# A change to a kernel

A Trainium2 kernel in Tile for eight cores. Each change is traced through the code before it is run; then its result is given, and at the end why.

## The reference

~~~python
import numpy as np
import jax
import jax.numpy as jnp
def _softmax(x, axis=-1):
    return jax.nn.softmax(x, axis=axis)
def _gelu(x):
    return jax.nn.gelu(x, approximate=True)
def _silu(x):
    return jax.nn.silu(x)
def _sigmoid(x):
    return jax.nn.sigmoid(x)
def _layernorm(x, axis=-1, eps=1e-05):
    m = jnp.mean(x, axis=axis, keepdims=True)
    v = jnp.var(x, axis=axis, keepdims=True)
    return (x - m) / jnp.sqrt(v + eps)
def _scatter_add(tgt, idx, src, axis=0):
    return tgt.at[idx].add(src)
def _segment_sum(src, seg, n):
    return jax.ops.segment_sum(src, seg, n)
kernel_name = 'mk_prb_d1_jaxref_r4_4f3c0f'
def setup_float32(seed: int=0):
    np.random.seed(seed)
    _w = jnp.asarray
    def _L0_attn_setup():
        import jax, jax.numpy as jnp
        import numpy as np
        N_HEADS = 16
        MAX_DIST = 64
        key = jax.random.key(0)
        ks = jax.random.split(key, 7)
        B, S, D = (16, 128, 256)
        hd = D // N_HEADS
        num_rel = 2 * MAX_DIST + 1
        s = 0.02
        return {'x': jax.random.normal(ks[0], (B, S, D), dtype=jnp.float32), 'Wq': jax.random.normal(ks[1], (D, D), dtype=jnp.float32) * s, 'Wk': jax.random.normal(ks[2], (D, D), dtype=jnp.float32) * s, 'Wv': jax.random.normal(ks[3], (D, D), dtype=jnp.float32) * s, 'Eq': jax.random.normal(ks[4], (num_rel, hd), dtype=jnp.float32) * s, 'Ek': jax.random.normal(ks[5], (num_rel, hd), dtype=jnp.float32) * s, 'Ev': jax.random.normal(ks[6], (num_rel, hd), dtype=jnp.float32) * s}
    _L0_attn_in = _L0_attn_setup()
    def _L0_ffn_setup():
        import jax, jax.numpy as jnp
        import numpy as np
        NUM_EXPERTS = 8
        NUM_SELECTED = 2
        EXPERT_CAPACITY = 128
        NUM_GROUPS = 8
        def _routing(xg, w_router):
            G, T, H = xg.shape
            logits = jnp.einsum('gth,he->gte', xg, w_router)
            probs = jax.nn.softmax(logits, axis=-1)
            _gate, idx = jax.lax.top_k(probs, NUM_SELECTED)
            idx_kt = jnp.swapaxes(idx, 1, 2).reshape(G, -1)
            expert_mask = jax.nn.one_hot(idx_kt, NUM_EXPERTS, dtype=jnp.int32)
            priority = jnp.cumsum(expert_mask, axis=1) * expert_mask - 1
            priority = priority.reshape(G, NUM_SELECTED, T, NUM_EXPERTS)
            priority = jnp.swapaxes(priority, 1, 2).max(axis=2)
            dispatch = jax.nn.one_hot(priority, EXPERT_CAPACITY, dtype=xg.dtype)
            combine = probs[..., None] * dispatch
            return (dispatch, combine)
        key = jax.random.key(0)
        k1, k2, k3, k4 = jax.random.split(key, 4)
        B, S, H, F = (8, 512, 256, 1024)
        return {'x': jax.random.normal(k1, (B, S, H), jnp.float32), 'w_router': jax.random.normal(k2, (H, NUM_EXPERTS), jnp.float32) * 0.02, 'wi': jax.random.normal(k3, (NUM_EXPERTS, H, F), jnp.float32) * 0.02, 'wo': jax.random.normal(k4, (NUM_EXPERTS, F, H), jnp.float32) * 0.02}
    _L0_ffn_in = _L0_ffn_setup()
    _d = {'L0_attn_x': _L0_attn_in['x'], 'L0_attn_Wq': _L0_attn_in['Wq'], 'L0_attn_Wk': _L0_attn_in['Wk'], 'L0_attn_Wv': _L0_attn_in['Wv'], 'L0_attn_Eq': _L0_attn_in['Eq'], 'L0_attn_Ek': _L0_attn_in['Ek'], 'L0_attn_Ev': _L0_attn_in['Ev'], 'L0_ffn_w_router': _L0_ffn_in['w_router'], 'L0_ffn_wi': _L0_ffn_in['wi'], 'L0_ffn_wo': _L0_ffn_in['wo']}
    _x0 = _d['L0_attn_x']
    _d['L0_attn_x'] = jax.random.normal(jax.random.fold_in(jax.random.key(0), 1), (8, 1024, 256), dtype=_x0.dtype)
    del _x0
    return _d
def reference_float32(L0_attn_x, L0_attn_Wq, L0_attn_Wk, L0_attn_Wv, L0_attn_Eq, L0_attn_Ek, L0_attn_Ev, L0_ffn_w_router, L0_ffn_wi, L0_ffn_wo):
    def _L0_attn_ref(x, Wq, Wk, Wv, Eq, Ek, Ev):
        import jax, jax.numpy as jnp
        import numpy as np
        N_HEADS = 16
        MAX_DIST = 64
        B, S, D = x.shape
        H = N_HEADS
        hd = D // H
        r = jnp.arange(S)
        rel = jnp.clip(r[:, None] - r[None, :], -MAX_DIST, MAX_DIST) + MAX_DIST
        def proj(W):
            return jnp.einsum('bsd,de->bse', x, W).reshape(B, S, H, hd).transpose(0, 2, 1, 3)
        q, k, v = (proj(Wq), proj(Wk), proj(Wv))
        a_q = Eq[rel]
        a_k = Ek[rel]
        a_v = Ev[rel]
        content = jnp.einsum('bhld,bhmd->bhlm', q, k)
        rel_k = jnp.einsum('bhld,lmd->bhlm', q, a_k)
        rel_q = jnp.einsum('bhmd,lmd->bhlm', k, a_q)
        pos_pos = jnp.einsum('lmd,lmd->lm', a_q, a_k)
        scale = 1.0 / hd ** 0.5
        logits = (content + rel_k + rel_q + pos_pos) * scale
        attn = jax.nn.softmax(logits, axis=-1)
        out = jnp.einsum('bhlm,bhmd->bhld', attn, v) + jnp.einsum('bhlm,lmd->bhld', attn, a_v)
        return out.transpose(0, 2, 1, 3).reshape(B, S, D)
    def _L0_ffn_ref(x, w_router, wi, wo):
        import jax, jax.numpy as jnp
        import numpy as np
        NUM_EXPERTS = 8
        NUM_SELECTED = 2
        EXPERT_CAPACITY = 128
        NUM_GROUPS = 8
        def _routing(xg, w_router):
            G, T, H = xg.shape
            logits = jnp.einsum('gth,he->gte', xg, w_router)
            probs = jax.nn.softmax(logits, axis=-1)
            _gate, idx = jax.lax.top_k(probs, NUM_SELECTED)
            idx_kt = jnp.swapaxes(idx, 1, 2).reshape(G, -1)
            expert_mask = jax.nn.one_hot(idx_kt, NUM_EXPERTS, dtype=jnp.int32)
            priority = jnp.cumsum(expert_mask, axis=1) * expert_mask - 1
            priority = priority.reshape(G, NUM_SELECTED, T, NUM_EXPERTS)
            priority = jnp.swapaxes(priority, 1, 2).max(axis=2)
            dispatch = jax.nn.one_hot(priority, EXPERT_CAPACITY, dtype=xg.dtype)
            combine = probs[..., None] * dispatch
            return (dispatch, combine)
        B, S, H = x.shape
        T = B * S // NUM_GROUPS
        xg = x.reshape(NUM_GROUPS, T, H)
        dispatch, combine = _routing(xg, w_router)
        expert_in = jnp.einsum('gth,gtec->gech', xg, dispatch)
        h = jax.nn.gelu(jnp.einsum('gech,ehf->gecf', expert_in, wi))
        expert_out = jnp.einsum('gecf,efh->gech', h, wo)
        out = jnp.einsum('gech,gtec->gth', expert_out, combine)
        return out.reshape(B, S, H)
    x = L0_attn_x
    xn = _layernorm(x, axis=-1)
    x = x + _L0_attn_ref(xn, L0_attn_Wq, L0_attn_Wk, L0_attn_Wv, L0_attn_Eq, L0_attn_Ek, L0_attn_Ev) + _L0_ffn_ref(xn, L0_ffn_w_router, L0_ffn_wi, L0_ffn_wo)
    return x
_drawn_inputs = setup_float32
def setup_float32(seed=0):
    import zlib
    import numpy as np
    out = dict(_drawn_inputs(seed))
    spreads = {}
    factors = {'L0_attn_Wq': 8.0,
     'L0_attn_Wk': 8.0,
     'L0_attn_Wv': 5.299,
     'L0_attn_Eq': 8.0,
     'L0_attn_Ek': 8.0,
     'L0_attn_Ev': 3.396,
     'L0_ffn_w_router': 2.834,
     'L0_ffn_wi': 2.693}
    for name, (base, spread) in spreads.items():
        noise = np.random.default_rng([zlib.crc32(name.encode()), seed]).standard_normal(out[name].shape)
        drawn = base * np.exp(spread * noise) if base else spread * noise
        out[name] = jnp.asarray(drawn.astype(out[name].dtype))
    for name, factor in factors.items():
        out[name] = (out[name] * factor).astype(out[name].dtype)
    return out
def setup_inputs():
    return {k: jnp.asarray(v).astype(jnp.bfloat16) for k, v in setup_float32(0).items()}
def reference(**inputs):
    out = reference_float32(**{k: v.astype(jnp.float32) for k, v in inputs.items()})
    return jax.tree.map(lambda v: v.astype(jnp.bfloat16), out)
~~~

## The kernel

This version passes the check below.

~~~python
import concourse.bass as bass
from concourse import mybir
BF = mybir.dt.bfloat16
F32 = mybir.dt.float32
I32 = mybir.dt.int32
U32 = mybir.dt.uint32
ALU = mybir.AluOpType
ACTF = mybir.ActivationFunctionType
AX = mybir.AxisListType
RW = 32 * 192 + 64
def input_shard_spec():
    return {"L0_attn_x": (("core_a", "core_b", "hbm"), None, None)}
def kernel(tc, ins, outs):
    from contextlib import ExitStack
    nc = tc.nc
    V, S, G, PE = nc.vector, nc.scalar, nc.gpsimd, nc.tensor
    x_d = ins["L0_attn_x"]
    out = outs[0]
    def mm(o, lhsT, rhs, start=True, stop=True):
        return PE.matmul(o, lhsT=lhsT, rhs=rhs, start=start, stop=stop, skip_group_check=True)
    scr0 = nc.dram_tensor("scr0", [256, 16], BF, kind="Internal")
    scr1 = nc.dram_tensor("scr1", [256, 16], BF, kind="Internal")
    xbuf = nc.dram_tensor("xbuf", [1024, 256], BF, kind="Internal")
    ebuf = nc.dram_tensor("ebuf", [1024, 256], BF, kind="Internal")
    skw = {(g, s): nc.dram_tensor(f"skw{g}{s}", [128, RW], BF, kind="Internal") for g in range(4) for s in "qk"}
    es = ExitStack()
    with es:
        base = es.enter_context(tc.sbuf_pool(name="base", bufs=1))
        lgp = es.enter_context(tc.psum_pool(name="lgp", bufs=2))
        pop = es.enter_context(tc.psum_pool(name="pop", bufs=1))
        msp = es.enter_context(tc.psum_pool(name="msp", bufs=3))
        def bank(name="mb"):
            return msp.tile([128, 512], F32, name=name, tag="mb")
        mo = ExitStack()
        mpool = mo.enter_context(tc.sbuf_pool(name="mpool", bufs=1, side="right"))
        eo_ = ExitStack()
        early = eo_.enter_context(tc.sbuf_pool(name="early", bufs=1, side="right"))
        xt = base.tile([128, 8, 256], BF, name="xt")
        xv = x_d[0].rearrange("(t p) d -> p t d", p=128)
        for c in range(4):
            nc.sync.dma_start(out=xt[:, 2 * c:2 * c + 2, :], in_=xv[:, 2 * c:2 * c + 2, :])
        Er, Eb = {}, {}
        for nm in ("q", "k", "v"):
            d = ins["L0_attn_E" + nm]
            Er[nm] = early.tile([128, 16], BF, name="Er" + nm)
            nc.scalar.dma_start(out=Er[nm][:], in_=d[0:128, :])
            Eb[nm] = early.tile([128, 2, 16], BF, name="Eb" + nm)
            nc.scalar.dma_start(out=Eb[nm][:, 0, :], in_=d[0:1, :].partition_broadcast(128))
            nc.scalar.dma_start(out=Eb[nm][:, 1, :], in_=d[128:129, :].partition_broadcast(128))
        Er1q = early.tile([128, 16], BF, name="Er1q")
        nc.scalar.dma_start(out=Er1q[:], in_=ins["L0_attn_Eq"][1:129, :])
        Wraw = {}
        for nm in ("q", "k", "v"):
            Wraw[nm] = early.tile([128, 2, 256], BF, name="W" + nm)
            nc.sync.dma_start(out=Wraw[nm][:], in_=ins["L0_attn_W" + nm][:, :].rearrange("(k p) e -> p k e", p=128))
        wr = early.tile([128, 2, 8], BF, name="wr")
        nc.sync.dma_start(out=wr[:], in_=ins["L0_ffn_w_router"][:, :].rearrange("(k p) e -> p k e", p=128))
        ident = base.tile([128, 128], BF, name="ident")
        identL = base.tile([128, 128], BF, name="identL")
        identR = base.tile([128, 128], BF, name="identR")
        ones = base.tile([128, 128], BF, name="ones")
        triu = base.tile([128, 128], BF, name="triu")
        anti = base.tile([128, 128], BF, name="anti")
        iota_e = base.tile([128, 8], F32, name="iota_e")
        mneg = {s: base.tile([128, 128], BF, name="mneg" + s) for s in "qk"}
        V.memset(ones[:], 1.0)
        G.affine_select(out=ident[:], in_=ones[:], pattern=[[-1, 128]], compare_op=ALU.is_equal, fill=0.0,
                        base=0, channel_multiplier=1)
        G.affine_select(out=anti[:], in_=ones[:], pattern=[[1, 128]], compare_op=ALU.is_equal, fill=0.0,
                        base=-127, channel_multiplier=1)
        G.memset(mneg["q"][:], -1.0)
        G.memset(mneg["k"][:], -1.0)
        G.affine_select(out=mneg["q"][:], in_=mneg["q"][:], pattern=[[1, 128]], compare_op=ALU.is_ge, fill=0.0,
                        base=-127, channel_multiplier=1)
        G.affine_select(out=mneg["k"][0:64], in_=mneg["k"][0:64], pattern=[[1, 128]], compare_op=ALU.is_ge, fill=0.0,
                        base=-63, channel_multiplier=1)
        G.affine_select(out=mneg["k"][64:128], in_=mneg["k"][64:128], pattern=[[1, 128]], compare_op=ALU.is_ge,
                        fill=0.0, base=-127, channel_multiplier=1)
        G.affine_select(out=triu[:], in_=ones[:], pattern=[[1, 128]], compare_op=ALU.is_ge, fill=0.0,
                        base=0, channel_multiplier=-1)
        G.iota(iota_e[:], pattern=[[128, 8]], base=0, channel_multiplier=0, allow_small_or_imprecise_dtypes=True)
        V.memset(identL[:], 0.0)
        V.memset(identR[:], 0.0)
        V.tensor_copy(identL[0:64, 0:64], ident[0:64, 0:64])
        V.tensor_copy(identR[64:128, 64:128], ident[64:128, 64:128])
        pidx = base.tile([128, 1], I32, name="pidx")
        pmod = base.tile([128, 1], I32, name="pmod")
        rowc = base.tile([128, 2], F32, name="rowc")
        G.iota(pidx[:], pattern=[[0, 1]], base=0, channel_multiplier=1)
        V.tensor_single_scalar(pmod[:], pidx[:], 31, op=ALU.bitwise_and)
        V.tensor_scalar(rowc[:, 0:1], pmod[:], 17.0, None, op0=ALU.is_equal)
        V.tensor_scalar(rowc[:, 1:2], pmod[:], 16.0, None, op0=ALU.is_equal)
        A = {nm: base.tile([128, 4, 1024], BF, name="A" + nm) for nm in ("q0", "q1", "k0", "k1")}
        Vt = [base.tile([128, 8, 288], BF, name=f"V{i}") for i in range(2)]
        EVT = base.tile([128, 256, 16], BF, name="EVT")
        EVC = base.tile([128, 64, 2, 16], BF, name="EVC")
        OT = base.tile([128, 4, 1024], BF, name="OT")
        OTp = base.tile([128, 4, 1024], BF, name="OTp")
        TK = base.tile([128, 128], BF, name="TK")
        TQ = base.tile([128, 128], BF, name="TQ")
        NB = 2
        bqs = [base.tile([128, 4, 832], BF, name=f"bq{i}") for i in range(NB)]
        bks = [base.tile([128, 4, 832], BF, name=f"bk{i}") for i in range(NB)]
        for b in bks:
            V.memset(b[64:128, :, 0:64], 0.0)
            V.memset(b[0:64, :, 768:832], 0.0)
        pp_ = es.enter_context(tc.sbuf_pool(name="pp_", bufs=3))
        stp = es.enter_context(tc.sbuf_pool(name="stp", bufs=1))
        stgs = [stp.tile([128, 64 + 16 * 192], BF, name=f"stg{i}") for i in range(3)]
        for s_ in stgs:
            V.memset(s_[:, 0:64], 0.0)
            V.memset(s_[:, 64:].rearrange("p (n c) -> p n c", c=192)[:, :, 128:192], 0.0)
        for i in range(2):
            V.memset(Vt[i][:], 1.0)
        st = early.tile([128, 8, 6], F32, name="st")
        mv = early.tile([128, 8, 2], F32, name="mv")
        rstd = early.tile([128, 8], F32, name="rstd")
        nmr = early.tile([128, 8], F32, name="nmr")
        epst = early.tile([128, 1], F32, name="epst")
        V.memset(epst[:], 1e-5)
        for t in range(8):
            V.bn_stats(st[:, t, :], xt[:, t, :])
            V.bn_aggr(mv[:, t, :], st[:, t, :])
        S.activation(rstd[:], mv[:, :, 1], ACTF.Ln, bias=epst[:])
        S.activation(rstd[:], rstd[:], ACTF.Exp, scale=-0.5)
        V.scalar_tensor_tensor(nmr[:], mv[:, :, 0], -1.0, rstd[:], op0=ALU.mult, op1=ALU.mult)
        xh = mpool.tile([128, 8, 256], BF, name="xh")
        xhT = early.tile([128, 2, 1024], BF, name="xhT")
        xlT = early.tile([128, 2, 1024], BF, name="xlT")
        Wp = {}
        for nm in ("q", "k"):
            Wp[nm] = early.tile([128, 2, 16, 32], BF, name="Wp" + nm)
            G.memset(Wp[nm][:], 0.0)
            for k in range(2):
                G.tensor_copy(Wp[nm][:, k, :, 0:16], Wraw[nm][:, k, :].rearrange("p (h d) -> p h d", d=16))
        Dd = {}
        for nm in ("q", "k", "v"):
            Dd[nm] = early.tile([128, 2, 16], BF, name="D" + nm)
            for i in range(2):
                V.tensor_tensor(Dd[nm][:, i, :], Er[nm][:], Eb[nm][:, i, :], op=ALU.subtract)
        Dq1 = early.tile([128, 16], BF, name="Dq1")
        V.tensor_tensor(Dq1[:], Er1q[:], Eb["q"][:, 0, :], op=ALU.subtract)
        ppt = early.tile([128, 2, 16], F32, name="ppt")
        pdf = early.tile([128, 2, 16], F32, name="pdf")
        ppr = early.tile([128, 2], F32, name="ppr")
        V.tensor_tensor(ppt[:, 0, :], Dd["q"][:, 0, :], Dd["k"][:, 0, :], op=ALU.mult)
        for a, nm in enumerate("qk"):
            V.tensor_tensor(pdf[:, a, :], Eb[nm][:, 1, :], Eb[nm][:, 0, :], op=ALU.subtract)
        V.tensor_tensor(ppt[:, 1, :], pdf[:, 0, :], pdf[:, 1, :], op=ALU.mult)
        V.reduce_sum(ppr[:], ppt[:], axis=AX.X)
        V.tensor_tensor(ppr[:, 0:1], ppr[:, 0:1], ppr[:, 1:2], op=ALU.subtract)
        Ds = early.tile([128, 2, 4, 32], BF, name="Ds")
        V.memset(Ds[:], 0.0)
        V.tensor_copy(Ds[:, 0, :, 0:16], Dd["k"][:, 1:2, :].to_broadcast([128, 4, 16]))
        V.tensor_copy(Ds[:, 1, :, 0:16], Dq1[:].unsqueeze(1).to_broadcast([128, 4, 16]))
        V.tensor_copy(Ds[:, 0, :, 17:18], ppr[:, 0:1].unsqueeze(1).to_broadcast([128, 4, 1]))
        for n, (tab, mov) in enumerate(((TK, anti), (TQ, ident))):
            tp = bank("tp")
            mm(tp[:, 0:128], Ds[:, n, :, :], mov[:])
            V.tensor_copy(tab[:], tp[:, 0:128])
        bvec = base.tile([128, 4], F32, name="bvec")
        bp = bank("bp")
        for a, nm in enumerate(("q", "k")):
            ebs = early.tile([128, 2, 4, 32], BF, name="Ebs" + nm)
            V.memset(ebs[:], 0.0)
            for i in range(2):
                V.tensor_copy(ebs[:, i, :, 0:16], Eb[nm][:, i:i + 1, :].to_broadcast([128, 4, 16]))
                mm(bp[:, 2 * a + i:2 * a + i + 1], ebs[0:1, i, :, :], ones[0:1, 0:1])
        for i in range(2):
            V.tensor_tensor(bvec[:, i:i + 1], bp[:, i:i + 1], rowc[:, 0:1], op=ALU.add)
            V.tensor_tensor(bvec[:, 2 + i:3 + i], bp[:, 2 + i:3 + i], rowc[:, 1:2], op=ALU.subtract)
        for t in range(8):
            V.tensor_scalar(xh[:, t, :], xt[:, t, :], mv[:, t, 0:1], rstd[:, t:t + 1], op0=ALU.subtract, op1=ALU.mult)
        ev = 0
        for hf in range(2):
            for k in range(2):
                tp = bank("tp")
                for tt in range(4):
                    t = hf * 4 + tt
                    mm(tp[:, tt * 128:(tt + 1) * 128], xh[:, t, k * 128:(k + 1) * 128], ident[:])
                (S.copy if k else V.tensor_copy)(xhT[:, k, hf * 512:(hf + 1) * 512], tp[:])
        def proj(g):
            for a, nm in enumerate(("k", "q")):
                b0 = 2 if nm == "k" else 0
                for hf in range(2):
                    pj = bank("pj")
                    for k in range(2):
                        mm(pj[:], Wp[nm][:, k, 4 * g:4 * g + 4, :], xhT[:, k, hf * 512:(hf + 1) * 512], k == 0, k == 1)
                    for i in range(2):
                        dst = A[nm + str(i)][:, g, hf * 512:(hf + 1) * 512]
                        bv = bvec[:, b0 + i:b0 + i + 1]
                        if i == 0:
                            S.activation(dst, pj[:], ACTF.Identity, bias=bv)
                        else:
                            V.tensor_scalar(dst, pj[:], bv, None, op0=ALU.add)
        for g in range(4):
            proj(g)
        for t in range(8):
            pj = bank("pj")
            for k in range(2):
                mm(pj[:, 0:256], xhT[:, k, t * 128:(t + 1) * 128], Wraw["v"][:, k, :], k == 0, k == 1)
            for i in range(2):
                V.tensor_tensor(Vt[i][:, t, 0:272].rearrange("p (h d) -> p h d", d=17)[:, :, 0:16],
                                pj[:, 0:256].rearrange("p (h d) -> p h d", d=16),
                                Eb["v"][:, i:i + 1, :].to_broadcast([128, 16, 16]), op=ALU.add)
        def ev_tables():
            zt = early.tile([128, 16], BF, name="zt")
            V.memset(zt[:], 0.0)
            nc.sync.dma_start(out=scr0[0:128, :], in_=zt[:])
            nc.sync.dma_start(out=scr0[128:256, :], in_=Dd["v"][:, 0, :])
            nc.sync.dma_start(out=scr1[0:128, :], in_=Dd["v"][:, 1, :])
            nc.sync.dma_start(out=scr1[128:256, :], in_=zt[:])
            G.memset(EVC[:], 0.0)
            for i, sc in enumerate((scr0[:, :], scr1[:, :])):
                er = early.tile([128, 128, 16], BF, name="er")
                nc.sync.dma_start(out=er[:], in_=bass.AP(tensor=sc.tensor, offset=sc.offset + 16,
                                                         ap=[[16, 128], [16, 128], [1, 16]]))
                for c4 in range(4):
                    tp = bank("tp")
                    mm(tp[:], anti[:], er[:, c4 * 32:c4 * 32 + 32, :])
                    S.copy(EVT[:, i * 128 + c4 * 32:i * 128 + c4 * 32 + 32, :],
                           tp[:].rearrange("p (c d) -> p c d", d=16))
            G.tensor_copy(EVC[64:128, :, 0, :], EVT[64:128, 192:256, :])
            G.tensor_copy(EVC[0:64, :, 1, :], EVT[0:64, 0:64, :])
        idx = mpool.tile([128, 2, 8], U32, name="idx")
        pk = mpool.tile([128, 2, 8], F32, name="pk")
        zx = mpool.tile([128, 256], BF, name="zx")
        V.memset(zx[:], 0.0)
        nc.sync.dma_start(out=xbuf[:, :].rearrange("(p n) d -> p n d", n=8), in_=zx[:].unsqueeze(1).to_broadcast([128, 8, 256]))
        def router():
            for t2 in range(4):
                tp = bank("tp")
                for tt in range(2):
                    t = t2 * 2 + tt
                    xf = early.tile([128, 256], F32, name="xf", bufs=2)
                    xl = early.tile([128, 256], BF, name="xl", bufs=2)
                    G.tensor_scalar(xf[:], xt[:, t, :], mv[:, t, 0:1], rstd[:, t:t + 1],
                                    op0=ALU.subtract, op1=ALU.mult)
                    G.tensor_tensor(xl[:], xf[:], xh[:, t, :], op=ALU.subtract)
                    for k in range(2):
                        mm(tp[:, k * 256 + tt * 128:k * 256 + (tt + 1) * 128], xl[:, k * 128:(k + 1) * 128], ident[:])
                V.tensor_copy(xlT[:, :, t2 * 256:(t2 + 1) * 256], tp[:].rearrange("p (k l) -> p k l", k=2))
            lgs = early.tile([128, 8, 8], F32, name="lgs")
            m8 = early.tile([128, 8, 8], F32, name="m8")
            rp = bank("rp")
            for t in range(8):
                for n, (src, k) in enumerate(((xhT, 0), (xhT, 1), (xlT, 0), (xlT, 1))):
                    mm(rp[:, t * 8:t * 8 + 8], src[:, k, t * 128:(t + 1) * 128], wr[:, k, :], n == 0, n == 3)
            V.tensor_copy(lgs[:], rp[:, 0:64].rearrange("p (t e) -> p t e", e=8))
            for t in range(8):
                V.max(m8[:, t, :], lgs[:, t, :])
            mk = early.tile([128, 2, 8, 8], BF, name="mk")
            for kk in range(2):
                V.tensor_tensor(mk[:, kk], lgs[:], m8[:, :, kk:kk + 1].to_broadcast([128, 8, 8]), op=ALU.is_equal)
            pr = early.tile([128, 8, 8], F32, name="pr")
            ssum = early.tile([128, 8], F32, name="ssum")
            V.tensor_tensor(pr[:], lgs[:], m8[:, :, 0:1].to_broadcast([128, 8, 8]), op=ALU.subtract)
            S.activation(pr[:], pr[:], ACTF.Exp)
            V.reduce_sum(ssum[:], pr[:], axis=AX.X)
            V.reciprocal(ssum[:], ssum[:])
            V.tensor_tensor(pr[:], pr[:], ssum[:].unsqueeze(2).to_broadcast([128, 8, 8]), op=ALU.mult)
            cp = bank("cp")
            mkf = mk[:].rearrange("p k t e -> p (k t) e")
            mm(cp[:, 0:128], triu[:], mk[:].rearrange("p k t e -> p (k t e)"), True, False)
            for s in range(15):
                mm(cp[:, (s + 1) * 8:128], ones[:], mkf[:, s:s + 1, :].to_broadcast([128, 15 - s, 8]), False, s == 14)
            cm = early.tile([128, 3, 2, 8, 8], F32, name="cm")
            rd = early.tile([128, 3, 2, 8], F32, name="rd")
            V.tensor_tensor(cm[:, 0], cp[:, 0:128].rearrange("p (k t e) -> p k t e", k=2, t=8), mk[:], op=ALU.mult)
            for kk in range(2):
                V.tensor_tensor(cm[:, 1, kk], mk[:, kk], iota_e[:].unsqueeze(1).to_broadcast([128, 8, 8]), op=ALU.mult)
                V.tensor_tensor(cm[:, 2, kk], mk[:, kk], pr[:], op=ALU.mult)
            V.reduce_sum(rd[:].rearrange("p a k t -> p (a k t)"), cm[:].rearrange("p a k t e -> p (a k t) e"), axis=AX.X)
            V.tensor_copy(pk[:], rd[:, 2])
            ovf = early.tile([128, 2, 8], F32, name="ovf")
            V.tensor_scalar(ovf[:], rd[:, 0], 128.5, 4096.0, op0=ALU.is_gt, op1=ALU.mult)
            V.scalar_tensor_tensor(ovf[:], rd[:, 0], -1.0, ovf[:], op0=ALU.add, op1=ALU.add)
            V.tensor_tensor(idx[:], ovf[:], rd[:, 1], op=ALU.add)
            for kk in range(2):
                for t in range(8):
                    G.indirect_dma_start(out=xbuf[:, :], out_offset=bass.IndirectOffsetOnAxis(ap=idx[:, kk, t:t + 1], axis=0),
                                         in_=xh[:, t, :], in_offset=None, bounds_check=1023, oob_is_err=False)
        wts = {}
        def load_wi(e):
            w = wpool.tile([128, 2, 1024], BF, name="wi")
            nc.sync.dma_start(out=w[:], in_=ins["L0_ffn_wi"][e].rearrange("(k p) f -> p k f", p=128))
            wts["i", e] = w
        def load_wo(e):
            w = wpool.tile([128, 8, 256], BF, name="wo")
            nc.sync.dma_start(out=w[:], in_=ins["L0_ffn_wo"][e].rearrange("(k p) f -> p k f", p=128))
            wts["o", e] = w
        def moe():
            hst = mpool2.tile([128, 4, 8, 128], BF, name="hst")
            gth = mpool2.tile([128, 8, 2, 256], BF, name="gth")
            G.memset(gth[:], 0.0)
            load_wi(0)
            for eb in range(2):
                for e in range(4 * eb, 4 * eb + 4):
                    if e % 4 < 3:
                        load_wi(e + 1)
                    xs = wpool.tile([128, 256], BF, name="xs")
                    nc.sync.dma_start(out=xs[:], in_=xbuf[e * 128:(e + 1) * 128, :])
                    gp = bank("gp")
                    for k in range(2):
                        mm(gp[:, k * 128:(k + 1) * 128], xs[:, k * 128:(k + 1) * 128], ident[:])
                    ein = wpool.tile([128, 2, 128], BF, name="ein")
                    V.tensor_copy(ein[:], gp[:, 0:256].rearrange("p (k c) -> p k c", k=2))
                    yield
                    wi = wts["i", e]
                    for hf in range(2):
                        hp = bank("hp")
                        for ff in range(4):
                            f = hf * 4 + ff
                            for k in range(2):
                                mm(hp[:, ff * 128:(ff + 1) * 128], wi[:, k, f * 128:(f + 1) * 128], ein[:, k, :],
                                   k == 0, k == 1)
                        V.tensor_copy(hst[:, e % 4, hf * 4:hf * 4 + 4, :], hp[:].rearrange("p (f c) -> p f c", f=4))
                        yield
                load_wo(4 * eb)
                for e2 in range(4):
                    S.activation(hst[:, e2], hst[:, e2], ACTF.Gelu_apprx_tanh)
                if eb == 0:
                    load_wi(4)
                for e in range(4 * eb, 4 * eb + 4):
                    if e % 4 < 3:
                        load_wo(e + 1)
                    ep = bank("ep")
                    for f in range(8):
                        mm(ep[:, 0:256], hst[:, e % 4, f, :], wts["o", e][:, f, :], f == 0, f == 7)
                    eo = wpool.tile([128, 256], BF, name="eo")
                    V.tensor_copy(eo[:], ep[:, 0:256])
                    nc.sync.dma_start(out=ebuf[e * 128:(e + 1) * 128, :], in_=eo[:])
                    yield
            for t in range(8):
                for kk in range(2):
                    G.indirect_dma_start(out=gth[:, t, kk, :], out_offset=None, in_=ebuf[:, :],
                                         in_offset=bass.IndirectOffsetOnAxis(ap=idx[:, kk, t:t + 1], axis=0),
                                         bounds_check=1023, oob_is_err=False)
            for t in range(8):
                tm = wpool.tile([128, 256], F32, name="tm")
                V.scalar_tensor_tensor(tm[:], gth[:, t, 0, :], pk[:, 0, t:t + 1], xt[:, t, :], op0=ALU.mult, op1=ALU.add)
                V.scalar_tensor_tensor(xt[:, t, :], gth[:, t, 1, :], pk[:, 1, t:t + 1], tm[:], op0=ALU.mult, op1=ALU.add)
            yield
        stn = [0]
        def tables(g):
            if True:
                for s in "qk":
                    src = A["k0"] if s == "q" else A["q0"]
                    tab = TQ if s == "q" else TK
                    for jp in range(2):
                        stg = stgs[stn[0] % 3]
                        stn[0] += 1
                        for th in range(2):
                            kb = [bank("kb") for _ in range(2)]
                            for tt in range(4):
                                T = th * 4 + tt
                                for jj in range(2):
                                    rows = slice(32 * (2 * jp + jj), 32 * (2 * jp + jj) + 32)
                                    mm(kb[jj][:, tt * 128:(tt + 1) * 128], src[rows, g, 128 * T:128 * T + 128], tab[rows, :])
                            for jj in range(2):
                                for tt in range(4):
                                    n = 64 + (jj * 8 + th * 4 + tt) * 192
                                    c = 127
                                    V.scalar_tensor_tensor(stg[:, n:n + 128], mneg[s][:],
                                                           kb[jj][:, tt * 128 + c:tt * 128 + c + 1],
                                                           kb[jj][:, tt * 128:tt * 128 + 128], op0=ALU.mult, op1=ALU.add)
                            yield
                        d = skw[g, s]
                        if jp == 0:
                            nc.sync.dma_start(out=d[:, 0:64 + 16 * 192], in_=stg[:])
                        else:
                            nc.sync.dma_start(out=d[:, 64 + 16 * 192:RW], in_=stg[:, 64:])
        def skew(d, p0, j0, nj, T0, nT, d0, n):
            a = d[:, :]
            off = a.offset + p0 * (RW - 1) + 63 + (j0 * 8 + T0) * 192 + d0
            return bass.AP(tensor=a.tensor, offset=off, ap=[[RW - 1, 64], [8 * 192, nj], [192, nT], [1, n]])
        bsel = {}
        def load_b(hf, g):
            i = (hf * 4 + g) % NB
            bsel[hf, g] = (bqs[i], bks[i])
            for s, b in (("q", bqs[i]), ("k", bks[i])):
                d = skw[g, s]
                for h in range(2):
                    ps = slice(64 * h, 64 * h + 64)
                    nc.sync.dma_start(out=b[ps, :, 64 * h:64 * h + 768].rearrange("p j (t c) -> p j t c", c=192),
                                      in_=skew(d, 64 * h, 0, 4, 4 * hf, 4, 64 * h, 192))
                if s == "q" and hf == 0:
                    nc.sync.dma_start(out=b[0:64, :, 768:832], in_=skew(d, 0, 0, 4, 4, 1, 0, 64)[:, :, 0])
                if s == "q" and hf == 1:
                    nc.sync.dma_start(out=b[64:128, :, 0:64], in_=skew(d, 64, 0, 4, 3, 1, 192, 64)[:, :, 0])
        PW = {}
        def step(g, hf, T, po, first, last):
            lo = hf * 512
            dl = 128 * T
            Tl = T - 4 * hf
            P = pp_.tile([128, 4, 512], BF, name="P")
            bd = min(max(dl + 64, lo), lo + 512)
            pieces = [(i, a, b) for i, a, b in ((0, lo, bd), (1, bd, lo + 512)) if b > a]
            diag = 0 <= Tl < 4
            left = T > 0 and 1 <= Tl <= 4
            right = T < 7 and -1 <= Tl <= 2
            if diag or left or right:
                bq, bk = bsel[hf, g]
            for pair in range(2):
                lg = lgp.tile([128, 2, 512], F32, name="lg", tag="lg")
                js = [(jj, pair * 2 + jj) for jj in range(2)]
                for jj, j in js:
                    rows = slice(32 * j, 32 * j + 32)
                    for n, (i, a, b) in enumerate(pieces):
                        mm(lg[:, jj, a - lo:b - lo], A[f"k{i}"][rows, g, dl:dl + 128], A[f"q{i}"][rows, g, a:b], n == 0, False)
                for jj, j in js:
                    if diag:
                        o = lg[:, jj, dl - lo:dl - lo + 128]
                        mm(o, ident[:], bq[:, j, 192 * Tl + 64:192 * Tl + 192], False, False)
                        mm(o, bk[:, j, 192 * Tl + 64:192 * Tl + 192], ident[:], False, True)
                    if left:
                        mm(lg[:, jj, dl - 64 - lo:dl - lo], identL[:], bq[:, j, 192 * Tl:192 * Tl + 64], False, False)
                    if right:
                        mm(lg[:, jj, dl + 128 - lo:dl + 192 - lo], identR[:], bq[:, j, 192 * Tl + 192:192 * Tl + 256], False, False)
                for jj, j in js:
                    if left:
                        mm(lg[0:64, jj, dl - 64 - lo:dl - lo], bk[:, j, 192 * Tl:192 * Tl + 64], ident[:, 64:128], False, True)
                    if right:
                        mm(lg[64:128, jj, dl + 128 - lo:dl + 192 - lo], bk[:, j, 192 * Tl + 192:192 * Tl + 256],
                           ident[:, 0:64], False, True)
                S.activation(P[:, pair * 2:pair * 2 + 2, :], lg[:], ACTF.Exp, scale=0.25)
            if diag:
                G.tensor_copy(PW["d"][:, :, Tl, g, :], P[:, :, dl - lo:dl - lo + 128].rearrange("p j l -> p l j"))
            if left:
                with tc.high_priority():
                    V.tensor_copy(PW["c"][0:64, :, Tl - 1, g, :], P[0:64, :, dl - 64 - lo:dl - lo].rearrange("p j l -> p l j"))
            if right:
                with tc.high_priority():
                    V.tensor_copy(PW["c"][64:128, :, Tl + 1, g, :], P[64:128, :, dl + 128 - lo:dl + 192 - lo].rearrange("p j l -> p l j"))
            def pv():
                for j in range(4):
                    h = 4 * g + j
                    for pi, (i, a, b) in enumerate(pieces):
                        mm(po[32 * j:32 * j + 32, a - lo:b - lo], Vt[i][:, T, h * 17:h * 17 + 32],
                           P[:, j, a - lo:b - lo], first and pi == 0, last)
            return pv
        pend = []
        def flush():
            while pend:
                pend.pop(0)()
        def run(hf, g, Ts, partial):
            po = pop.tile([128, 512], F32, name="po")
            lo = hf * 512
            for n, T in enumerate(Ts):
                pv = step(g, hf, T, po, n == 0, n == len(Ts) - 1)
                flush()
                pend.append(pv)
                yield
            def evac():
                with tc.high_priority():
                    if partial:
                        V.tensor_copy(OTp[:, g, lo:lo + 512], po[:])
                    else:
                        V.tensor_tensor(OT[:, g, lo:lo + 512], po[:], OTp[:, g, lo:lo + 512], op=ALU.add)
            pend.append(evac)
        def rel_v(hf, rvp):
            RV = OTp[0:64, :, hf * 512:hf * 512 + 512]
            RVT = rvp.tile([128, 64, 16], BF, name="RVT")
            pd = PW["d"][:].rearrange("p l t g j -> p l (t g j)")
            pc = PW["c"][:].rearrange("p l t g j -> p l (t g j)")
            for b in range(4):
                rb = bank("rb")
                rv4 = rb[0:64, :].rearrange("p (h i d) -> p h i d", h=2, i=16)
                for i in range(16):
                    mm(rv4[:, :, i, :], pc[:, b * 16 + i, :], EVC[:, b * 16 + i, :, :], i == 0, False)
                for h in range(2):
                    for i in range(16):
                        pl = h * 64 + b * 16 + i
                        mm(rv4[:, h, i, :], pd[:, pl, :], EVT[:, 64 + pl, :], False, h == 1 and i == 15)
                for h in range(2):
                    V.tensor_copy(RV.rearrange("p g (e h b i) -> p h b i g e", h=2, b=4, i=16)[:, h, b],
                                  rv4[:, h].rearrange("p i (g e) -> p i g e", e=4))
            for dh in range(2):
                tb = bank("tb")
                for d8 in range(8):
                    mm(tb[:, d8 * 64:(d8 + 1) * 64], RV[:, (dh * 8 + d8) // 4, (d8 % 4) * 128:(d8 % 4) * 128 + 128], ident[0:64, 0:64])
                V.tensor_copy(RVT[:, :, dh * 8:dh * 8 + 8], tb[:].rearrange("p (d x) -> p x d", d=8))
            return RVT
        def finalize(hf, RVT, mine, fin):
            for tl in range(4):
                t = hf * 4 + tl
                tp = bank("tp")
                for g in range(4):
                    mm(tp[:, g * 128:(g + 1) * 128], OT[:, g, t * 128:(t + 1) * 128], ident[:])
                tv = tp[:].rearrange("p (h d) -> p h d", d=32)
                rc = fin.tile([128, 16, 1], F32, name="rc", bufs=2)
                nm_ = fin.tile([128, 16, 16], F32, name="nm_", bufs=2)
                V.reciprocal(rc[:], tv[:, :, 16:17])
                V.tensor_tensor(nm_[:], tv[:, :, 0:16], RVT[:, tl * 16:(tl + 1) * 16, :], op=ALU.add)
                V.tensor_tensor(nm_[:], nm_[:], rc[:].to_broadcast([128, 16, 16]), op=ALU.mult)
                V.tensor_tensor(mine[:, tl, :], nm_[:].rearrange("p h d -> p (h d)"), xt[:, t, :], op=ALU.add)
        def send(hf, mine, every):
            with tc.collective(replica_groups=[list(range(8))], shared_outs=[every[:]], sems=1) as cc:
                (recv,) = cc.sems
                cc.remote_dma_broadcast_einops(every[:].rearrange("p r t d -> p r (t d)"),
                                               mine[:].rearrange("p t d -> p (t d)"),
                                               remote_sem=recv, repeat="R p f -> S p R f")
                cc.wait_inc(recv, 16, acquire=[every[:]])
            for r in range(8):
                (nc.sync if r % 2 == 0 else nc.scalar).dma_start(
                    out=out[r, hf * 512:(hf + 1) * 512].rearrange("(t p) d -> p t d", p=128), in_=every[:, r])
        def chain(*gens):
            for gen in gens:
                yield from gen
        def advance(gen, n):
            for _ in range(n):
                if next(gen, "end") == "end":
                    return False
            return True
        ev_tables()
        pw_ = es.enter_context(tc.sbuf_pool(name="pw_", bufs=1))
        fin = pw_
        PW.update({"d": pw_.tile([128, 128, 4, 4, 4], BF, name="PWd"), "c": pw_.tile([128, 64, 4, 4, 4], BF, name="PWc")})
        G.memset(PW["c"][64:128, :, 0], 0.0)
        def A_(g):
            return chain(run(0, g, (5, 6, 7), True), run(1, g, (0, 1, 2), True))
        def B_(hf, g):
            return run(hf, g, (4, 3, 2, 1, 0) if hf == 0 else (3, 4, 5, 6, 7), False)
        def drain(gen):
            while advance(gen, 1):
                pass
        es.enter_context(tc.manual_schedule(engines={mybir.EngineType.PE}))
        tg = [tables(g) for g in range(4)]
        advance(tg[0], 3)
        for _ in A_(0):
            advance(tg[0], 1)
        drain(tg[0])
        load_b(0, 0)
        for n, _ in enumerate(A_(1)):
            advance(tg[1], 1)
        drain(tg[1])
        load_b(0, 1)
        router()
        for _ in A_(2):
            advance(tg[2], 1)
        for _ in B_(0, 0):
            advance(tg[2], 1)
        drain(tg[2])
        load_b(0, 2)
        eo_.close()
        mpool2 = mo.enter_context(tc.sbuf_pool(name="mpool2", bufs=1, side="right", reuse_waits="tile"))
        wpool = mo.enter_context(tc.sbuf_pool(name="wpool", bufs=2, side="right", reuse_waits="tile"))
        mg = moe()
        for _ in A_(3):
            advance(tg[3], 1)
        for _ in B_(0, 1):
            advance(tg[3], 1)
            advance(mg, 1)
        drain(tg[3])
        load_b(0, 3)
        for _ in B_(0, 2):
            advance(mg, 1)
        load_b(1, 0)
        for _ in B_(0, 3):
            advance(mg, 1)
        load_b(1, 1)
        flush()
        RVT = rel_v(0, fin)
        G.memset(PW["c"][64:128, :, 0], 0.0)
        G.memset(PW["c"][0:64, :, 3], 0.0)
        for g in range(4):
            for n, _ in enumerate(B_(1, g)):
                advance(mg, 1)
                if g == 3 and n == 0:
                    while advance(mg, 1):
                        pass
                    mo.close()
                    fin2 = es.enter_context(tc.sbuf_pool(name="fin2", bufs=1, side="right"))
                    mines = [fin2.tile([128, 4, 256], BF, name=f"mine{h}") for h in range(2)]
                    everys = [fin2.tile([128, 8, 4, 256], BF, name=f"every{h}") for h in range(2)]
                    finalize(0, RVT, mines[0], fin2)
                    send(0, mines[0], everys[0])
            if g < 2:
                load_b(1, g + 2)
        flush()
        RVT = rel_v(1, fin)
        finalize(1, RVT, mines[1], fin2)
        send(1, mines[1], everys[1])
~~~

## The check

Each version is built for the chip and then run in the instruction-level simulator with its race detector on. The run must end, and the outputs must be finite and agree with the reference within bounds. A version can fail by a data race, a semaphore race, a deadlock, NaN or inf, wrong values, a read of memory that it has not written, or a refusal by the build. The simulator fills memory that was never written with NaN and refuses most reads of bytes that still belong to an earlier tile. Tile gives a tile its slot at its first write; tiles of one tag take their slots in the order in which the code first writes them, while other ready work may be reordered; a deadlock over slots is found when the kernel is built. The race detector takes semaphore waits and drains, with what follows from them, as order. Queue order serves between TensorE's matmuls and transposes, except in the row-tile case below; on another engine it does not order a compute instruction's write after an earlier compute instruction's read, whatever the distance. It also counts as data races, when nothing orders them, two engines on one PSUM bank and 32-partition quadrant, reads included; two matmuls from different row tiles of one tiling mode into one bank and quadrant; and two Pool instructions in which different Q7 cores both read or both write the same 16 partitions, the cores being counted from each operand's start partition. A wait on an engine's compute instruction covers its earlier compute instructions. Most reads of SBUF or PSUM bytes last written under another tensor's name are refused, padding included.

## Change 1, to the kernel above

~~~diff
--- before.py
+++ after.py
@@ -105,13 +105,19 @@
             V.memset(b[64:128, :, 0:64], 0.0)
             V.memset(b[0:64, :, 768:832], 0.0)
         pp_ = es.enter_context(tc.sbuf_pool(name="pp_", bufs=3))
-        stp = es.enter_context(tc.sbuf_pool(name="stp", bufs=1))
+        pw_ = es.enter_context(tc.sbuf_pool(name="pw_", bufs=1))
+        PW = [{"d": pw_.tile([128, 128, 4, 4, 4], BF, name="PWd"), "c": pw_.tile([128, 64, 4, 4, 4], BF, name="PWc")}, None]
+        G.memset(PW[0]["c"][64:128, :, 0], 0.0)
+        RVTs = [pw_.tile([128, 64, 16], BF, name=f"RVT{i}") for i in range(2)]
+        st_ = ExitStack()
+        stp = st_.enter_context(tc.sbuf_pool(name="stp", bufs=1))
         stgs = [stp.tile([128, 64 + 16 * 192], BF, name=f"stg{i}") for i in range(3)]
         for s_ in stgs:
             V.memset(s_[:, 0:64], 0.0)
             V.memset(s_[:, 64:].rearrange("p (n c) -> p n c", c=192)[:, :, 128:192], 0.0)
         for i in range(2):
-            V.memset(Vt[i][:], 1.0)
+            V.memset(Vt[i][:, :, 0:272].rearrange("p t (h d) -> p t h d", d=17)[:, :, :, 16:17], 1.0)
+            V.memset(Vt[i][:, :, 272:288], 0.0)
         st = early.tile([128, 8, 6], F32, name="st")
         mv = early.tile([128, 8, 2], F32, name="mv")
         rstd = early.tile([128, 8], F32, name="rstd")
@@ -239,7 +245,9 @@
                     G.tensor_tensor(xl[:], xf[:], xh[:, t, :], op=ALU.subtract)
                     for k in range(2):
                         mm(tp[:, k * 256 + tt * 128:k * 256 + (tt + 1) * 128], xl[:, k * 128:(k + 1) * 128], ident[:])
+                yield
                 V.tensor_copy(xlT[:, :, t2 * 256:(t2 + 1) * 256], tp[:].rearrange("p (k l) -> p k l", k=2))
+            yield
             lgs = early.tile([128, 8, 8], F32, name="lgs")
             m8 = early.tile([128, 8, 8], F32, name="m8")
             rp = bank("rp")
@@ -259,6 +267,8 @@
             V.reduce_sum(ssum[:], pr[:], axis=AX.X)
             V.reciprocal(ssum[:], ssum[:])
             V.tensor_tensor(pr[:], pr[:], ssum[:].unsqueeze(2).to_broadcast([128, 8, 8]), op=ALU.mult)
+            yield
+            yield
             cp = bank("cp")
             mkf = mk[:].rearrange("p k t e -> p (k t) e")
             mm(cp[:, 0:128], triu[:], mk[:].rearrange("p k t e -> p (k t e)"), True, False)
@@ -388,7 +398,6 @@
                     nc.sync.dma_start(out=b[0:64, :, 768:832], in_=skew(d, 0, 0, 4, 4, 1, 0, 64)[:, :, 0])
                 if s == "q" and hf == 1:
                     nc.sync.dma_start(out=b[64:128, :, 0:64], in_=skew(d, 64, 0, 4, 3, 1, 192, 64)[:, :, 0])
-        PW = {}
         def step(g, hf, T, po, first, last):
             lo = hf * 512
             dl = 128 * T
@@ -425,13 +434,13 @@
                            ident[:, 0:64], False, True)
                 S.activation(P[:, pair * 2:pair * 2 + 2, :], lg[:], ACTF.Exp, scale=0.25)
             if diag:
-                G.tensor_copy(PW["d"][:, :, Tl, g, :], P[:, :, dl - lo:dl - lo + 128].rearrange("p j l -> p l j"))
+                G.tensor_copy(PW[hf]["d"][:, :, Tl, g, :], P[:, :, dl - lo:dl - lo + 128].rearrange("p j l -> p l j"))
             if left:
                 with tc.high_priority():
-                    V.tensor_copy(PW["c"][0:64, :, Tl - 1, g, :], P[0:64, :, dl - 64 - lo:dl - lo].rearrange("p j l -> p l j"))
+                    V.tensor_copy(PW[hf]["c"][0:64, :, Tl - 1, g, :], P[0:64, :, dl - 64 - lo:dl - lo].rearrange("p j l -> p l j"))
             if right:
                 with tc.high_priority():
-                    V.tensor_copy(PW["c"][64:128, :, Tl + 1, g, :], P[64:128, :, dl + 128 - lo:dl + 192 - lo].rearrange("p j l -> p l j"))
+                    V.tensor_copy(PW[hf]["c"][64:128, :, Tl + 1, g, :], P[64:128, :, dl + 128 - lo:dl + 192 - lo].rearrange("p j l -> p l j"))
             def pv():
                 for j in range(4):
                     h = 4 * g + j
@@ -458,11 +467,11 @@
                     else:
                         V.tensor_tensor(OT[:, g, lo:lo + 512], po[:], OTp[:, g, lo:lo + 512], op=ALU.add)
             pend.append(evac)
-        def rel_v(hf, rvp):
+        def rel_v(hf):
             RV = OTp[0:64, :, hf * 512:hf * 512 + 512]
-            RVT = rvp.tile([128, 64, 16], BF, name="RVT")
-            pd = PW["d"][:].rearrange("p l t g j -> p l (t g j)")
-            pc = PW["c"][:].rearrange("p l t g j -> p l (t g j)")
+            RVT = RVTs[hf]
+            pd = PW[hf]["d"][:].rearrange("p l t g j -> p l (t g j)")
+            pc = PW[hf]["c"][:].rearrange("p l t g j -> p l (t g j)")
             for b in range(4):
                 rb = bank("rb")
                 rv4 = rb[0:64, :].rearrange("p (h i d) -> p h i d", h=2, i=16)
@@ -475,13 +484,15 @@
                 for h in range(2):
                     V.tensor_copy(RV.rearrange("p g (e h b i) -> p h b i g e", h=2, b=4, i=16)[:, h, b],
                                   rv4[:, h].rearrange("p i (g e) -> p i g e", e=4))
+                yield
             for dh in range(2):
                 tb = bank("tb")
                 for d8 in range(8):
                     mm(tb[:, d8 * 64:(d8 + 1) * 64], RV[:, (dh * 8 + d8) // 4, (d8 % 4) * 128:(d8 % 4) * 128 + 128], ident[0:64, 0:64])
                 V.tensor_copy(RVT[:, :, dh * 8:dh * 8 + 8], tb[:].rearrange("p (d x) -> p x d", d=8))
-            return RVT
-        def finalize(hf, RVT, mine, fin):
+                yield
+        def finalize(hf, mine, fin):
+            RVT = RVTs[hf]
             for tl in range(4):
                 t = hf * 4 + tl
                 tp = bank("tp")
@@ -494,6 +505,7 @@
                 V.tensor_tensor(nm_[:], tv[:, :, 0:16], RVT[:, tl * 16:(tl + 1) * 16, :], op=ALU.add)
                 V.tensor_tensor(nm_[:], nm_[:], rc[:].to_broadcast([128, 16, 16]), op=ALU.mult)
                 V.tensor_tensor(mine[:, tl, :], nm_[:].rearrange("p h d -> p (h d)"), xt[:, t, :], op=ALU.add)
+                yield
         def send(hf, mine, every):
             with tc.collective(replica_groups=[list(range(8))], shared_outs=[every[:]], sems=1) as cc:
                 (recv,) = cc.sems
@@ -513,71 +525,73 @@
                     return False
             return True
         ev_tables()
-        pw_ = es.enter_context(tc.sbuf_pool(name="pw_", bufs=1))
-        fin = pw_
-        PW.update({"d": pw_.tile([128, 128, 4, 4, 4], BF, name="PWd"), "c": pw_.tile([128, 64, 4, 4, 4], BF, name="PWc")})
-        G.memset(PW["c"][64:128, :, 0], 0.0)
-        def A_(g):
-            return chain(run(0, g, (5, 6, 7), True), run(1, g, (0, 1, 2), True))
-        def B_(hf, g):
-            return run(hf, g, (4, 3, 2, 1, 0) if hf == 0 else (3, 4, 5, 6, 7), False)
         def drain(gen):
             while advance(gen, 1):
                 pass
+        def A_(hf, g, partial=True):
+            return run(hf, g, (5, 6, 7) if hf == 0 else (0, 1, 2), partial)
+        def B_(hf, g, partial=False):
+            return run(hf, g, (4, 3, 2, 1, 0) if hf == 0 else (3, 4, 5, 6, 7), partial)
+        def kick(n):
+            kk = bank("kk")
+            for _ in range(n):
+                mm(kk[:], ident[:], A["q0"][:, 0, 0:512])
+        def fill(main, *gens):
+            for _ in main:
+                for f in gens:
+                    advance(f, 1)
         es.enter_context(tc.manual_schedule(engines={mybir.EngineType.PE}))
-        tg = [tables(g) for g in range(4)]
-        advance(tg[0], 3)
-        for _ in A_(0):
-            advance(tg[0], 1)
-        drain(tg[0])
+        tabs = [tables(g) for g in range(4)]
+        tg = chain(*tabs)
+        rt = router()
+        advance(tg, 2)
+        fill(A_(0, 0), tg)
+        fill(chain(A_(0, 1), A_(0, 2)), tg, rt)
         load_b(0, 0)
-        for n, _ in enumerate(A_(1)):
-            advance(tg[1], 1)
-        drain(tg[1])
+        fill(chain(A_(0, 3), A_(1, 0), A_(1, 1)), tg, rt)
+        drain(rt)
         load_b(0, 1)
-        router()
-        for _ in A_(2):
-            advance(tg[2], 1)
-        for _ in B_(0, 0):
-            advance(tg[2], 1)
-        drain(tg[2])
-        load_b(0, 2)
         eo_.close()
         mpool2 = mo.enter_context(tc.sbuf_pool(name="mpool2", bufs=1, side="right", reuse_waits="tile"))
         wpool = mo.enter_context(tc.sbuf_pool(name="wpool", bufs=2, side="right", reuse_waits="tile"))
         mg = moe()
-        for _ in A_(3):
-            advance(tg[3], 1)
-        for _ in B_(0, 1):
-            advance(tg[3], 1)
-            advance(mg, 1)
-        drain(tg[3])
+        kick(10)
+        fill(B_(0, 0), tg)
+        drain(tabs[2])
+        load_b(0, 2)
+        fill(B_(0, 1), tg, mg)
+        drain(tg)
         load_b(0, 3)
-        for _ in B_(0, 2):
-            advance(mg, 1)
+        st_.close()
+        pw2 = es.enter_context(tc.sbuf_pool(name="pw2", bufs=1, reuse_waits="tile"))
+        PW[1] = {"d": pw2.tile([128, 128, 4, 4, 4], BF, name="PWd1"), "c": pw2.tile([128, 64, 4, 4, 4], BF, name="PWc1")}
+        G.memset(PW[1]["c"][0:64, :, 3], 0.0)
+        fill(B_(0, 2), mg)
         load_b(1, 0)
-        for _ in B_(0, 3):
-            advance(mg, 1)
+        fill(B_(0, 3), mg)
         load_b(1, 1)
+        rv0 = rel_v(0)
+        rv1 = rel_v(1)
+        b = B_(1, 0)
+        advance(b, 1)
+        fill(b, rv0, mg)
+        load_b(1, 2)
+        fill(B_(1, 1), rv0, mg)
+        load_b(1, 3)
+        fill(B_(1, 2, True), mg)
+        drain(mg)
+        mo.close()
+        fin2 = es.enter_context(tc.sbuf_pool(name="fin2", bufs=1, side="right"))
+        mines = [fin2.tile([128, 4, 256], BF, name=f"mine{h}") for h in range(2)]
+        everys = [fin2.tile([128, 8, 4, 256], BF, name=f"every{h}") for h in range(2)]
+        f0 = finalize(0, mines[0], fin2)
+        b = B_(1, 3, True)
+        advance(b, 1)
+        fill(b, f0)
+        drain(f0)
+        send(0, mines[0], everys[0])
+        fill(chain(A_(1, 2, False), A_(1, 3, False)), rv1)
+        drain(rv1)
         flush()
-        RVT = rel_v(0, fin)
-        G.memset(PW["c"][64:128, :, 0], 0.0)
-        G.memset(PW["c"][0:64, :, 3], 0.0)
-        for g in range(4):
-            for n, _ in enumerate(B_(1, g)):
-                advance(mg, 1)
-                if g == 3 and n == 0:
-                    while advance(mg, 1):
-                        pass
-                    mo.close()
-                    fin2 = es.enter_context(tc.sbuf_pool(name="fin2", bufs=1, side="right"))
-                    mines = [fin2.tile([128, 4, 256], BF, name=f"mine{h}") for h in range(2)]
-                    everys = [fin2.tile([128, 8, 4, 256], BF, name=f"every{h}") for h in range(2)]
-                    finalize(0, RVT, mines[0], fin2)
-                    send(0, mines[0], everys[0])
-            if g < 2:
-                load_b(1, g + 2)
-        flush()
-        RVT = rel_v(1, fin)
-        finalize(1, RVT, mines[1], fin2)
+        drain(finalize(1, mines[1], fin2))
         send(1, mines[1], everys[1])
~~~

### Trace

1. The diff in order.
- The left side now holds `pp_`, then `pw_` (PWd, PWc, two RVTs), then `stp` in its own stack `st_`. `PW` becomes a list indexed by `hf`.
- The `Vt` memsets shrink to column 16 of each 17 plus columns 272:288.
- `router` becomes a generator with four yields in its loop, one after it and two before `cp`.
- `step` writes `PW[hf]`.
- `rel_v` and `finalize` become generators, and `RVTs[hf]` replaces the returned tile.
- `A_` and `B_` take `hf` and `partial`. `kick` adds ten matmuls into an "mb" bank.
- The driver is new: `st_.close()`, then `pw2` for `PW[1]`. For half 1, groups 2 and 3 run B first as the partial and A last. `rv1` is interleaved with those A runs.

2. Are all bytes of `Vt` written before a matmul reads them? The projection writes d 0:16 of each 17 in columns 0:272, and the new memsets write column 16 of each and 272:288. The stationary slice for h=15 is 255:287, inside the tile. Column 272 onward being 0 instead of 1 only feeds output rows above 16 of that head, which `tv[:, :, 0:16]` and `16:17` never take. This closes.

3. Space on the left, in bytes per partition.
- Base: xt 4096, six 128-wide tiles 1536, iota 32, mneg 512, pidx/pmod/rowc 96, A 32768, Vt 9216, EVT 8192, EVC 4096, OT and OTp 16384, TK/TQ 512, bq/bk 26624, bvec 32. This gives 104096.
- `pp_` adds 12288 and `pw_` adds 16384+8192+4096=28672, giving 145056. `stp` adds 18816, giving 163872. After `st_.close()`, `pw2` adds 24576 to 145056 instead, giving 169632.
- Right, during the moe: mpool 4736, mpool2 16384, wpool 2*(4096+4096+512+512+512+1024)=21504, giving 42624.
- The peak is 169632+42624=212256. The Trainium skill's SBUF page leaves about 208 KiB, which is 212992. unchanged
- The early phase is near 163872+4736+28000, well below. `fin2` takes 36864+2176=39040, less than the moe pools it replaces.

4. Do the tables finish before `load_b`? Each `tables(g)` has 8 yields, and its last DMA is issued on the next advance. Advances of `tg` run 2, then 3 (5), then 6 (11), and table 0 needs 9 before `load_b(0, 0)`. Nine more give 20, and table 1 needs 17 before `load_b(0, 1)`. Five in `B_(0, 0)` give 25, exactly the call that ends table 2. `drain(tg)` ends table 3 before `load_b(0, 3)`. The A runs use T 5,6,7 for half 0 and 0,1,2 for half 1, so diag, left and right are false and `bsel` is not read.

5. The b slots are `(hf*4+g) % 2`. `load_b(0,2)` follows `B_(0,0)`, `load_b(0,3)` follows `B_(0,1)`, `load_b(1,0)` follows `B_(0,2)`, `load_b(1,1)` follows `B_(0,3)`, `load_b(1,2)` follows `B_(1,0)` and `load_b(1,3)` follows `B_(1,1)`. Each load comes after the slot's last reader in the code, so Tile orders it.

6. Can "mb" with three slots deadlock now that the router holds `tp` over a yield? Between the matmuls into `tp` and its `V.tensor_copy`, one table step takes two kb banks. That makes three tiles, and the kb reads stand before the copy. The fourth tile, the next `tp`, comes after the copy. `kk` has no reader and is released after its matmuls. No cycle appears.

7. Is `PW[1]` complete for `rel_v(1)`? T=4..7 writes d at Tl 0..3. Left, at T=5,6,7, writes c rows 0:64 at 0..2. Right, at T=3..6, writes rows 64:128 at 0..3. The missing c[0:64, :, 3] is what `G.memset(PW[1]["c"][0:64, :, 3], 0.0)` writes. All four `B_(1, g)` stand before `rv1`. For half 0 the missing block c[64:128, :, 0] has its own memset. Both are full.

8. `rel_v` uses `OTp[0:64, :, hf*512:hf*512+512]` as its buffer. For half 0, is every partial already consumed? The last evac, of `B_(0,3)`, is in `pend` when `B_(0,3)` ends. `advance(b, 1)` runs one step of `B_(1, 0)`, whose `flush()` emits that evac. Only then does `rv0` advance, so it is in order. The half-1 partials of groups 0 and 1 lie in columns 512:1024 and are untouched.

9. The same question for half 1. `B_(1, 2, True)` and `B_(1, 3, True)` put their sums in OTp by `V.tensor_copy(OTp[:, g, lo:lo + 512], po[:])`, g=2,3, columns 512:1024. They are consumed by the evacs of `A_(1, 2, False)` and `A_(1, 3, False)`: `V.tensor_tensor(OT..., po[:], OTp[:, g, lo:lo + 512], op=ALU.add)`.
- Loop `fill(chain(A_(1, 2, False), A_(1, 3, False)), rv1)`, trip 1: step T=0 of group 2 flushes the group 3 partial evac, then `rv1` advances with b=0. Its copies write `RV.rearrange("p g (e h b i) -> ...")[:, h, b]`, with 512=4*2*4*16 and the g axis running over all four groups. For b=0 they overwrite columns e*128+h*64+0..15 of OTp[0:64, 2, 512:] and of group 3.
- Trips 2 and 3 overwrite b=1 and b=2. Trip 4 first runs step T=0 of group 3, whose flush emits the group 2 evac. By then three quarters of OTp[0:64, 2, 512:1024] holds rel_v results.
- Trip 4's `rv1` writes b=3, so group 3 is wholly overwritten in rows 0:64. Its evac is emitted only at the final `flush()`, after `drain(rv1)`.

10. Does Tile repair this? It tracks accesses in traced order, so the evac is made to wait for the rel_v copy and reads the new data. The order is definite and no race arises, but the data are wrong. OT[0:64, 2:4, 512:] becomes the A sum plus rel_v numbers, and the sums over T=3..7 are lost. Rows 0:64 are heads j=0,1, the denominator row 16 among them, so heads 8, 9, 12 and 13 of positions 512..1023 get wrong numerators and denominators. Each denominator loses about five eighths of its terms. The values hold no NaN fill, since those bytes were all written.

11. Remaining places: `finalize(0)` runs after `rv0` has had nine advances for its six yields. `drain(mg)` precedes `mo.close()`, and the moe updates of `xt` precede both finalizes. `st_` is the top of the left side when closed, because no pool is opened on the left between `stp` and `st_.close()`: `mpool2` and `wpool` are on the right, and `ev_tables` opens no pool.

12. Weighing: the OTp overwrite is certain on every schedule and large. The only rival is the thin space margin, which would refuse the build if the usable size were below the peak of 212256. The forecast is a completed run whose second half carries wrong, finite values.

Verdict before the run: it gives wrong values (chance of passing: 4 in 100).

### Result

The version gave wrong values.

~~~text
AssertionError: relative error 4.116724e+07 > 2e-2
assert 41167238.28939035 < 0.02
~~~

## Trying a fix

Steps 9 and 10 of the trace found this fault. The relative error 4.116724e+07 against 2e-2 fits exponentials divided by wrong denominators. `rel_v(1)` needs a buffer holding no pending partial: columns 0:512 of `OTp` are consumed, and `rv0` has finished with them.

~~~diff
--- before.py
+++ after.py
@@ -469,5 +469,5 @@
             pend.append(evac)
         def rel_v(hf):
-            RV = OTp[0:64, :, hf * 512:hf * 512 + 512]
+            RV = OTp[0:64, :, 0:512]
             RVT = RVTs[hf]
             pd = PW[hf]["d"][:].rearrange("p l t g j -> p l (t g j)")
~~~

The B partials of groups 2 and 3 stay intact in columns 512:1024 until their evacs. `rv0` gets nine advances for six yields, so its last transpose precedes the first copy of `rv1` in the code, and Tile makes that copy wait for the reads. No later code reads half 0 of `OTp`, and no space is added. The remaining risk is another value fault hidden by the large error; the table counts, `PW` coverage and `finalize` order show none. Chance of passing: 93 in 100.

The patched version passed the check.

The pass confirms that the shared scratch in half 1's columns was the fault; the patched version was not run on a chip. The patch cures it: the parked sums reach their evacs, the new order of A and B stays, and no space is added. The forecast's "No later code reads half 0 of `OTp`" is false: the transposes of `rel_v(1)` read the scratch there. The link from foreign denominators to the size of the error was not tested.

## Why change 1 failed

Tile orders accesses as traced, so scratch that overlaps a parked value is safe only when the parked value's reader is emitted before the scratch writer. The rule comes from how Tile tracks accesses. Before the change, B came last in each half and a `flush()` stood in front of each `rel_v`, so every evac of that half had read its part of OTp by then. A chip would compute the same wrong values, since the clobber is itself ordered.

The trace in hindsight. Step 9 decided it, with step 10 on why no race arises. Step 4's counts hold: `tg` is one chain, and the call that runs a table's tail DMA also enters the next table and reaches its first yield, so tables 0, 1 and 2 end on calls 9, 17 and 25; `drain(tabs[2])` then finds its generator finished. Step 10 goes too far in one point: it says that OT[0:64, 2:4, 512:] as a whole becomes the A sum plus rel_v numbers, and that heads 8 and 9 are wrong for all positions 512..1023. By step 9 the group 2 evac is emitted before `rv1` writes b=3, so a quarter of group 2's columns, e*128+h*64+48..63, still holds the parked sums and comes out right. The verdict does not depend on it. The result settles the space doubt and step 6's freedom from deadlock, since the build went through. The pass of the patched version bears out the rest of the new driver, steps 7 and 8 included.

To carry over. When generators are interleaved or a partial sum's order is swapped, list every tile region that doubles as scratch and check that each parked value's deferred reader is emitted before the first scratch write that overlaps the value.
